# A change to a kernel

A Trainium2 kernel in Tile for eight cores. Each change is traced through the code before it is run; then its result is given, and at the end why.

## The inputs

From the reference program:

~~~python
kernel_name = 'mk_seq_preln_d1_jaxref_r8_27410b'
~~~

The reference program's inputs, by name, type and shape, before any split over the cores:

~~~text
L0_attn_hidden_states: bfloat16 [4, 512, 256]
L0_attn_norm1_w: bfloat16 [256]
L0_attn_in_proj_w: bfloat16 [256, 1288]
L0_attn_conv_w: bfloat16 [768, 4]
L0_attn_conv_b: bfloat16 [768]
L0_attn_dt_bias: bfloat16 [8]
L0_attn_A_log: bfloat16 [8]
L0_attn_D_param: bfloat16 [8]
L0_attn_mixer_norm_w: bfloat16 [512]
L0_attn_out_proj_w: bfloat16 [512, 256]
L0_attn_norm2_w: bfloat16 [256]
L0_attn_gate_w: bfloat16 [256, 704]
L0_attn_up_w: bfloat16 [256, 704]
L0_attn_down_w: bfloat16 [704, 256]
L0_ffn_gate_w: bfloat16 [256, 8]
L0_ffn_w1: bfloat16 [8, 256, 896]
L0_ffn_w2: bfloat16 [8, 896, 256]
L0_ffn_w3: bfloat16 [8, 256, 896]
~~~

## The kernel

This version passes the check below.

~~~python
import concourse.bass as bass
import concourse.tile as tile
from concourse import mybir
from concourse.replica_groups import get_cc_xor_peer_info
F32 = mybir.dt.float32
BF = mybir.dt.bfloat16
I32 = mybir.dt.int32
ALU = mybir.AluOpType
ACT = mybir.ActivationFunctionType
AX = mybir.AxisListType
ENG = mybir.EngineType
NE = 8
CAP = 96
N_ARMS = 256
def input_shard_spec():
    return {"L0_attn_hidden_states": (("core_a", "core_b"), None, None)}
def kernel(tc, ins, outs):
    nc = tc.nc
    out = outs[0]
    g = {k.replace("L0_attn_", "").replace("L0_ffn_", "f_"): v for k, v in ins.items()}
    with (
        tc.sbuf_pool(name="w", bufs=1) as wp,
        tc.sbuf_pool(name="a", bufs=1) as ap_,
        tc.sbuf_pool(name="r", bufs=3) as rp,
        tc.psum_pool(name="ps", bufs=6) as pp,
        tc.psum_pool(name="pacc", bufs=1) as pa,
    ):
        def W(shape, dt, name):
            return wp.tile(shape, dt, name=name)
        def A(shape, dt, name, tag=None):
            return ap_.tile(shape, dt, name=name, tag=tag or name)
        def PS(shape=(128, 512), dt=F32):
            return pp.tile(list(shape), dt, name="ps", tag="ps")
        def rsqrt(dst, src, eps, name):
            n = dst.shape[1]
            x = A([128, n], F32, name + "_x")
            xq = A([128, n], F32, name + "_q")
            y = A([128, n], I32, name + "_y")
            t = A([128, n], F32, name + "_t")
            yf = y[:].bitcast(F32)
            def sqx(xx):
                for i in range(n):
                    nc.vector.scalar_tensor_tensor(t[:, i:i + 1], yf[:, i:i + 1], yf[:, i:i + 1], xx[:, i:i + 1], ALU.mult, ALU.mult)
            return [lambda: nc.vector.tensor_scalar(x[:], src, float(eps), 16.0, ALU.add, ALU.mult),
                    lambda: nc.vector.tensor_scalar(y[:], x[:].bitcast(I32), -0.5, float(0x5F3759DF), ALU.mult, ALU.add),
                    lambda: nc.vector.tensor_scalar(xq[:], x[:], 0.25, None, ALU.mult),
                    lambda: sqx(x),
                    lambda: nc.vector.scalar_tensor_tensor(yf, t[:], 3.0, yf, ALU.subtract, ALU.mult),
                    lambda: sqx(xq),
                    lambda: nc.vector.scalar_tensor_tensor(dst, t[:], 3.0, yf, ALU.subtract, ALU.mult)]
        V, S, T, P, Q = nc.vector, nc.scalar, nc.tensor, nc.gpsimd, nc.sync
        ctx_m = tc.manual_schedule(engines={ENG.PE, ENG.Activation, ENG.DVE, ENG.Pool, ENG.SP})
        ctx_m.__enter__()
        hb = V.snap(V.partition_id() % 2)
        xb = W([128, 4, 256], BF, "xb")
        Q.dma_start(out=xb[:], in_=g["hidden_states"][0].rearrange("(j p) d -> p j d", p=128))
        inw = W([128, 2, 1288], BF, "inw")
        inw_src = g["in_proj_w"].rearrange("(k p) n -> p k n", p=128)
        Q.dma_start(out=inw[:, :, 512:1288], in_=inw_src[:, :, 512:1288])
        convw = W([128, 6, 4], BF, "convw")
        S.dma_start(out=convw[:], in_=g["conv_w"].rearrange("(t p) j -> p t j", p=128))
        n1w = W([128, 2], BF, "n1w")
        S.dma_start(out=n1w[:], in_=g["norm1_w"].rearrange("(k p) -> p k", p=128))
        def bc_row(eng, name, src, n):
            t = W([128, n], BF, name)
            eng.dma_start(out=t[:], in_=src[:].unsqueeze(0).to_broadcast((128, n)))
            return t
        zero = W([128, 512], BF, "zero")
        P.memset(zero[:].bitcast(F32), 0.0)
        dtb = bc_row(Q, "dtb", g["dt_bias"], 8)
        alog = bc_row(Q, "alog", g["A_log"], 8)
        vrow = W([1, 1536], BF, "vrow")
        for lo, n, nm in ((0, 768, "conv_b"), (768, 512, "mixer_norm_w"), (1280, 256, "norm2_w")):
            Q.dma_start(out=vrow[0:1, lo:lo + n], in_=g[nm][:].unsqueeze(0))
        dbc = bc_row(Q, "dbc", g["D_param"], 8)
        S.preload_act_table_set("natural_log_exp_and_others")
        def mask(name, dt, op, cm, step, base, n=128):
            t = W([128, n], dt, name)
            P.memset(t[:], 1.0)
            P.affine_select(out=t[:], in_=t[:], compare_op=op, fill=0.0, base=base,
                            pattern=[[step, n]], channel_multiplier=cm)
            return t
        eps_sc = W([128, 2], F32, "eps")
        epsn = W([128, 2], F32, "epsn")
        flag = W([128, 2, 2], F32, "flag")
        ident = mask("ident", BF, ALU.is_equal, 1, -1, 0)
        for t, i, val in ((eps_sc, 0, 1e-11 / (1.0 + 1e-6)), (eps_sc, 1, 1e-5), (epsn, 0, 512e-6), (epsn, 1, 256e-6)):
            P.memset(t[:, i:i + 1], val)
        for i in range(2):
            for j in range(2):
                P.memset(flag[:, i, j:j + 1], float(i == j))
        tri_le = mask("tri_le", BF, ALU.is_ge, -1, 1, 0)
        tri_gt = mask("tri_gt", BF, ALU.is_gt, 1, -1, 0)
        ones = W([128, 128], BF, "ones")
        P.memset(ones[:], 1.0)
        ones32 = W([128, 128], F32, "ones32")
        P.memset(ones32[:], 1.0)
        row1 = W([1, 128], BF, "row1")
        P.memset(row1[:], 1.0)
        trix = W([128, 128, 8], BF, "trix")
        sflag = A([128, 2], F32, "sflag")
        V.tensor_copy(sflag[:], flag[:, bass.ds(1 - hb, 1), :].rearrange("p a b -> p (a b)"))
        V.tensor_copy(trix[:], tri_le[:].unsqueeze(2).to_broadcast((128, 128, 8)))
        convw32 = W([128, 6, 4], F32, "convw32")
        diag = W([128, 6, 4, 128], BF, "diag")
        def mkd(eng, t, j):
            if eng is S:
                S.mul(diag[:, t, j, :], ident[:], convw32[:, t, j:j + 1])
            else:
                eng.tensor_scalar(diag[:, t, j, :], ident[:], convw32[:, t, j:j + 1], None, ALU.mult)
        P.tensor_copy(convw32[:], convw[:])
        for t in (1, 5):
            for j in range(4):
                mkd(P, t, j)
        DI = W([128, 8, 128], BF, "DI")
        dbc32 = W([128, 8], F32, "dbc32")
        P.tensor_copy(dbc32[:], dbc[:])
        def mkDI(eng, hh):
            eng.tensor_scalar(DI[:, hh, :], ident[:], dbc32[:, hh:hh + 1], None, ALU.mult)
        for hh in range(3):
            mkDI(P, hh)
        wg = W([128, 2, 768], BF, "wg")
        wu = W([128, 2, 768], BF, "wu")
        wd = W([128, 6, 256], BF, "wd")
        Q.dma_start(out=inw[:, :, 0:512], in_=inw_src[:, :, 0:512])
        wout0 = W([128, 4, 256], BF, "wout0")
        Q.dma_start(out=wout0[:], in_=g["out_proj_w"].rearrange("(k p) n -> p k n", p=128))
        Q.dma_start(out=wg[:, :, 0:704], in_=g["gate_w"].rearrange("(k p) n -> p k n", p=128))
        Q.dma_start(out=wu[:, :, 0:704], in_=g["up_w"].rearrange("(k p) n -> p k n", p=128))
        Q.dma_start(out=wd[:, 0:5, :], in_=g["down_w"][0:640].rearrange("(k p) n -> p k n", p=128))
        Q.dma_start(out=wd[0:64, 5, :], in_=g["down_w"][640:704])
        fgw = W([128, 2, 8], BF, "fgw")
        Q.dma_start(out=fgw[:], in_=g["f_gate_w"].rearrange("(k p) n -> p k n", p=128))
        w1a = W([128, NE, 2, 896], BF, "w1")
        w3a = W([128, NE, 2, 896], BF, "w3")
        w2a = W([128, NE, 7, 256], BF, "w2")
        w1, w3, w2 = ([t[:, e] for e in range(NE)] for t in (w1a, w3a, w2a))
        def load_expert(e):
            Q.dma_start(out=w1[e], in_=g["f_w1"][e].rearrange("(k p) n -> p k n", p=128))
            Q.dma_start(out=w3[e], in_=g["f_w3"][e].rearrange("(k p) n -> p k n", p=128))
            Q.dma_start(out=w2[e], in_=g["f_w2"][e].rearrange("(k p) n -> p k n", p=128))
        load_expert(0)
        s_send = A([128, 512], BF, "s_send")
        s_recv = A([128, 512], BF, "s_recv")
        osb = [A([128, 256], BF, f"osb{c}") for c in range(2)]
        gath = [A([128, 7, 256], BF, f"gath{c}") for c in range(2)]
        P.memset(wg[:, :, 704:768], 0.0)
        P.memset(wu[:, :, 704:768], 0.0)
        P.memset(wd[64:128, 5, :], 0.0)
        ident32 = mask("ident32", F32, ALU.is_equal, 1, -1, 0)
        for c in range(2):
            P.memset(gath[c][:].rearrange("p a b -> p (a b)").bitcast(F32), 0.0)
        iota1 = W([128, CAP], BF, "iota1")
        iota2 = W([128, 256 - CAP], BF, "iota2")
        P.iota(iota2[:], pattern=[[1, 256 - CAP]], base=CAP + 1, channel_multiplier=0, allow_small_or_imprecise_dtypes=True)
        P.iota(iota1[:], pattern=[[1, CAP]], base=1, channel_multiplier=0, allow_small_or_imprecise_dtypes=True)
        diags = [(t, j) for t in (0, 2, 4) for j in range(4)]
        def mkdiag(n):
            for _ in range(min(n, len(diags))):
                mkd(V, *diags.pop(0))
        acc = [pa.tile([128, 512], F32, name=f"acc{c}") for c in range(2)]
        def warm(n, cols=256):
            for _ in range(n):
                T.matmul(acc[0][:, 0:cols], zero[:, 0:128], zero[:, 0:cols], start=True, stop=True)
        def own(c):
            return xb[:, bass.ds(hb * 2 + c, 1), :].rearrange("p a d -> p (a d)")
        with (
            tc.collective(replica_groups=[list(range(8))], shared_outs=[s_recv[:], gath[0][:], gath[1][:]], sems=3) as cc,
        ):
            st = A([128, 3, 6], F32, "st")
            mv = A([128, 3, 2], F32, "mv")
            sc = A([128, 3], F32, "sc")
            r1 = A([128, 2], F32, "r1")
            n1w32 = W([128, 2], F32, "n1w32")
            h = A([128, 3, 256], BF, "h")
            negA = A([128, 8], F32, "negA")
            warm(9, 512)
            for c in range(2):
                V.bn_stats(st[:, c, :], own(c))
            for c in range(2):
                V.bn_aggr(mv[:, c, :], st[:, c, :])
            S.activation(sc[:, 0:2], mv[:, 0:2, 1], ACT.Ln, bias=eps_sc[:, 0:1])
            S.activation(sc[:, 0:2], sc[:, 0:2], ACT.Exp, scale=-0.5)
            V.bn_stats(st[:, 2, :], xb[:, 1, :])
            V.bn_aggr(mv[:, 2, :], st[:, 2, :])
            S.activation(sc[:, 2:3], mv[:, 2, 1:2], ACT.Ln, bias=eps_sc[:, 0:1])
            S.activation(sc[:, 2:3], sc[:, 2:3], ACT.Exp, scale=-0.5)
            S.activation(r1[:], mv[:, 0:2, 1], ACT.Ln, bias=eps_sc[:, 1:2])
            S.activation(r1[:], r1[:], ACT.Exp, scale=-0.5)
            for c in range(2):
                V.tensor_scalar(h[:, c, :], own(c), mv[:, c, 0:1], sc[:, c:c + 1], ALU.subtract, ALU.mult)
            V.tensor_tensor(sc[:, 2:3], sc[:, 2:3], sflag[:, 0:1], ALU.mult)
            V.tensor_scalar(h[:, 2, :], xb[:, 1, :], mv[:, 2, 0:1], sc[:, 2:3], ALU.subtract, ALU.mult)
            V.tensor_scalar(n1w32[:], n1w[:], (1.0 + 1e-6) ** -0.5, None, ALU.mult)
            hTp = [PS([128, 256], BF) for _ in range(2)]
            hTq = PS([128, 2, 128], BF)
            hT = [A([128, 260], BF, f"hT{k}") for k in range(2)]
            for c in range(2):
                for k in range(2):
                    T.transpose(hTp[k][:, 128 * c:128 * c + 128], h[:, c, 128 * k:128 * k + 128], ident[:])
            V.tensor_scalar(hT[0][:, 4:260], hTp[0][:], n1w32[:, 0:1], None, ALU.mult)
            S.mul(hT[1][:, 4:260], hTp[1][:], n1w32[:, 1:2])
            for k in range(2):
                T.transpose(hTq[:, k, :], h[:, 2, 128 * k:128 * k + 128], ident[:])
            S.activation(negA[:], alog[:], ACT.Exp)
            dtp = PS([128, 2, 8])
            for c in range(2):
                for k in range(2):
                    T.matmul(dtp[:, c, :], hT[k][:, 4 + 128 * c:132 + 128 * c], inw[:, k, 1280:1288],
                             start=(k == 0), stop=(k == 1))
            for k in range(2):
                V.tensor_scalar(hT[k][:, 0:4], hTq[:, k, 124:128], n1w32[:, k:k + 1], None, ALU.mult)
            def bcc(t, n=2):
                return t[:].unsqueeze(1).to_broadcast((128, n, 8))
            v = A([128, 2, 8], F32, "v")
            ex = A([128, 2, 8], F32, "ex")
            wv = A([128, 2, 8], F32, "wv")
            ln = A([128, 2, 8], F32, "ln")
            tt = A([128, 2, 8], F32, "tt")
            dt = A([128, 2, 8], F32, "dt")
            dAb = A([128, 2, 8], BF, "dAb")
            xbc = A([128, 6, 260], BF, "xbc", "b3b")
            pj = {}
            def proj(t):
                pj[t] = PS([128, 260])
                for k in range(2):
                    T.matmul(pj[t][:], inw[:, k, 512 + 128 * t:640 + 128 * t], hT[k][:], start=(k == 0), stop=(k == 1))
            def evac(t, eng):
                (V.tensor_copy if eng is V else S.copy)(xbc[:, t, :], pj[t][:])
            vp = PS([128, 8])
            for k in range(4):
                T.matmul(vp[:, k:k + 1], vrow[:, 768 + 128 * k:896 + 128 * k], row1[:, 0:1], start=True, stop=True)
            for k in range(2):
                T.matmul(vp[:, 4 + k:5 + k], vrow[:, 1280 + 128 * k:1408 + 128 * k], row1[:, 0:1], start=True, stop=True)
                T.matmul(vp[:, 6 + k:7 + k], vrow[:, 512 + 128 * k:640 + 128 * k], row1[:, 0:1], start=True, stop=True)
            cb32 = W([128, 2], F32, "cb32")
            mnw32 = W([128, 4], F32, "mnw32")
            n2w32 = W([128, 2], F32, "n2w32")
            dte = A([128, 3, 8], F32, "dte")
            ta = A([128, 2, 128, 8], BF, "ta", "b4a")
            bT = A([128, 256], BF, "bT")
            cT = A([128, 256], BF, "cT")
            xs = A([128, 2, 8, 64], BF, "xs")
            sz = A([128, 4, 256], BF, "sz")
            cvp = [None, None]
            def conv_x(c, ts):
                if ts[0] == 0:
                    cvp[c] = PS([128, 512])
                p = cvp[c]
                for t in ts:
                    for j in range(4):
                        T.matmul(p[:, 128 * t:128 * t + 128], xbc[:, t, 128 * c + 1 + j:128 * c + 129 + j],
                                 diag[:, t, j, :], start=(t == 0 and j == 0), stop=False, skip_group_check=True)
                if ts[-1] == 3:
                    T.matmul(p[:], row1[:], vrow[:, 0:512], start=False, stop=True, skip_group_check=True)
                    S.activation(xs[:, c].rearrange("p a b -> p (a b)"), p[:], ACT.Silu)
            def conv_bc(t, dst):
                p = PS([128, 256])
                for j in range(4):
                    T.matmul(p[:], diag[:, t, j, :], xbc[:, t, 1 + j:257 + j], start=(j == 0), stop=(j == 3))
                S.activation(dst[:], p[:], ACT.Silu, bias=cb32[:, t - 4:t - 3])
            def gate_z(tp):
                p = PS([128, 2, 256])
                for i in range(2):
                    t = 2 * tp + i
                    for k in range(2):
                        T.matmul(p[:, i, :], inw[:, k, 128 * t:128 * t + 128], hT[k][:, 4:260], start=(k == 0), stop=(k == 1))
                S.activation(sz[:, 2 * tp:2 * tp + 2, :], p[:], ACT.Silu)
            def hbc(s):
                return s.unsqueeze(2).to_broadcast((128, 8, 64))
            def cs(c):
                return slice(128 * c, 128 * c + 128)
            for t in range(6):
                proj(t)
            V.tensor_tensor(v[:], dtp[:], bcc(dtb), ALU.add)
            mkdiag(1)
            V.scalar_tensor_tensor(tt[:], v[:], -1.0, v[:], ALU.mult, ALU.min)
            S.activation(ex[:], tt[:], ACT.Exp)
            mkdiag(3)
            evac(0, V)
            evac(1, S)
            V.tensor_scalar(wv[:], ex[:], 1.0, None, ALU.add)
            S.activation(ln[:], wv[:], ACT.Ln)
            V.scalar_tensor_tensor(tt[:], wv[:], 1.0, ex[:], ALU.subtract, ALU.subtract)
            mkdiag(1)
            V.scalar_tensor_tensor(tt[:], v[:], 0.0, tt[:], ALU.max, ALU.subtract)
            evac(3, S)
            mkdiag(1)
            V.tensor_tensor(dt[:], ln[:], tt[:], ALU.add)
            mkdiag(1)
            for j in range(4):
                mkd(S, 3, j)
            V.scalar_tensor_tensor(dAb[:], dt[:], -1.0, bcc(negA), ALU.mult, ALU.mult)
            evac(2, V)
            mkdiag(1)
            conv_x(0, (0, 1))
            e23p = PS([128, 2, 16])
            T.matmul(e23p[:, 0, :], tri_gt[:], dAb[:].rearrange("p a b -> p (a b)"), start=True, stop=True)
            T.matmul(e23p[:, 1, :], ones[:], dAb[:].rearrange("p a b -> p (a b)"), start=True, stop=True)
            e23 = A([128, 2, 2, 8], F32, "e23")
            S.activation(e23[:].rearrange("p a b c -> p a (b c)"), e23p[:], ACT.Exp)
            S.preload_act_table_set("silu_and_others")
            V.tensor_copy(cb32[:], vp[:, 6:8])
            V.tensor_scalar(mnw32[:], vp[:, 0:4], 512.0 ** 0.5, None, ALU.mult)
            V.tensor_scalar(n2w32[:], vp[:, 4:6], 16.0, None, ALU.mult)
            evac(4, V)
            mkdiag(4)
            conv_x(0, (2, 3))
            conv_x(1, (0, 1, 2, 3))
            conv_bc(4, bT)
            evac(5, V)
            V.tensor_tensor(dte[:, 0, :], dt[:, 0, :], e23[:, 0, 0, :], ALU.mult)
            V.tensor_tensor(dte[:, 2, :], dt[:, 1, :], e23[:, 0, 1, :], ALU.mult)
            V.tensor_tensor(dte[:, 1, :], dte[:, 0, :], e23[:, 1, 1, :], ALU.mult)
            for c in range(2):
                V.tensor_tensor(ta[:, c], trix[:], dAb[:, c, :].unsqueeze(1).to_broadcast((128, 128, 8)), ALU.mult)
            btok = A([128, 2, 128], BF, "btok")
            xdec = A([128, 3, 8, 64], BF, "xdec", "b3a")
            xdt = A([128, 2, 8, 64], BF, "xdt")
            gate_z(0)
            conv_bc(5, cT)
            bp = PS([128, 2, 128], BF)
            for c in range(2):
                T.transpose(bp[:, c, :], bT[:, cs(c)], ident[:])
            V.tensor_tensor(xdec[:, 1], xs[:, 0], hbc(dte[:, 1, :]), ALU.mult)
            P.tensor_tensor(xdt[:, 0], xs[:, 0], hbc(dt[:, 0, :]), ALU.mult)
            P.tensor_tensor(xdt[:, 1], xs[:, 1], hbc(dt[:, 1, :]), ALU.mult)
            P.tensor_tensor(xdec[:, 0], xs[:, 0], hbc(dte[:, 0, :]), ALU.mult)
            for hh in range(3, 6):
                mkDI(V, hh)
            V.tensor_tensor(xdec[:, 2], xs[:, 1], hbc(dte[:, 2, :]), ALU.mult)
            V.tensor_copy(btok[:], bp[:])
            gm = A([128, 2, 128], BF, "gm")
            gate_z(1)
            S.preload_act_table_set("natural_log_exp_and_others")
            gp = PS([128, 2, 128])
            for c in range(2):
                T.matmul(gp[:, c, :], bT[:, cs(c)], cT[:, cs(c)], start=True, stop=True)
            sp = PS([128, 512])
            T.matmul(sp[:], btok[:, 0, :], xdec[:, 1].rearrange("p a b -> p (a b)"), start=True, stop=False)
            T.matmul(sp[:], btok[:, 1, :], xdec[:, 2].rearrange("p a b -> p (a b)"), start=False, stop=True)
            for hh in range(6, 8):
                mkDI(V, hh)
            V.tensor_tensor(gm[:], gp[:], tri_le[:].unsqueeze(1).to_broadcast((128, 2, 128)), ALU.mult)
            V.tensor_scalar(s_send[:], sp[:], sflag[:, 1:2], None, ALU.mult)
            for arm in tc.SwitchCoreId([ENG.Pool], n=N_ARMS):
                peer = get_cc_xor_peer_info(arm.logical, 1, node_id_4=arm.node_id_4)
                cc.remote_dma(s_recv[:], s_send[:], remote_sem=cc.sems[0], pid=peer.peer_pid,
                              routing_id=peer.peer_routing_id, dma_engine_mask=peer.peer_dma_mask)
                cc.wait_inc(cc.sems[0], peer.peer_dma_mask.bit_count(), acquire=[s_recv[:]])
            dummy = A([128, 16], BF, "dummy")
            Q.dma_start(out=dummy[:], in_=s_recv[:, 0:16])
            for e in range(1, NE):
                load_expert(e)
            s1d = A([128, 8, 64], F32, "s1d")
            sprev = A([128, 8, 64], BF, "sprev")
            P.tensor_tensor(s1d[:], s_recv[:].rearrange("p (a b) -> p a b", b=64), hbc(e23[:, 1, 0, :]), ALU.mult)
            Lm = A([128, 2, 8, 128], BF, "Lm", "b4b")
            Ea = A([128, 2, 8, 128], BF, "Ea", "b4c")
            M = A([128, 2, 8, 128], BF, "M", "b4d")
            ce = A([128, 2, 8, 128], BF, "ce", "b4e")
            wout = W([128, 4, 256], BF, "wout")
            res = A([128, 2, 256], F32, "res")
            xown = A([128, 2, 256], BF, "xown")
            def segs(q, lhs, dst):
                c, lo = q // 2, 4 * (q % 2)
                p = PS([128, 4, 128])
                T.matmul(p[:], lhs[:], ta[:, c, :, lo:lo + 4].rearrange("p t h -> p h t"), start=True, stop=True)
                S.activation(dst[:, c, lo:lo + 4, :], p[:], ACT.Exp)
            def mul_l(c):
                V.tensor_tensor(M[:, c], Lm[:, c], gm[:, c, :].unsqueeze(1).to_broadcast((128, 8, 128)), ALU.mult)
            def mul_c(c):
                V.tensor_tensor(ce[:, c], Ea[:, c], cT[:, cs(c)].unsqueeze(1).to_broadcast((128, 8, 128)), ALU.mult)
            def y_diag(c):
                for hh in range(8):
                    T.matmul(yo(c, hh), xdt[:, c, hh, :], M[:, c, hh, :], start=False, stop=False, skip_group_check=True)
            def y_off(c):
                for hh in range(8):
                    T.matmul(yo(c, hh), sprev[:, hh, :] if c else s_recv[:, 64 * hh:64 * hh + 64], ce[:, c, hh, :],
                             start=False, stop=(hh >= 6), skip_group_check=True)
            gT = A([128, 4, 256], BF, "gT")
            sq = A([128, 4, 256], BF, "sq")
            h1 = A([128, 2, 256], F32, "h1")
            rr = A([128, 2], F32, "rr")
            ss2 = A([128, 2], F32, "ss2")
            rs1 = A([128, 2], F32, "rs1")
            junk = A([128, 256], BF, "junk")
            xhr = A([128, 2, 256], F32, "xhr")
            h2 = A([128, 2, 256], BF, "h2")
            h2T = A([128, 2, 2, 128], BF, "h2T")
            junk2 = A([128, 256], BF, "junk2")
            def flip_h2(c):
                p = PS([128, 2, 128], BF)
                for k in range(2):
                    T.transpose(p[:, k, :], h2[:, c, 128 * k:128 * k + 128], ident[:])
                for k in range(2):
                    V.tensor_scalar(h2T[:, c, k, :], p[:, k, :], n2w32[:, k:k + 1], None, ALU.mult)
            gwf = W([128, 2, 8], F32, "gwf")
            gms = W([128, 8], F32, "gms")
            aT = A([128, 2, 6, 128], BF, "aT", "b3c")
            x2 = A([128, 2, 256], F32, "x2")
            x2hi = A([128, 2, 256], BF, "x2hi", "gT")
            x2lo = A([128, 2, 256], BF, "x2lo", "sq")
            x2T = A([128, 2, 2, 128], F32, "x2T")
            st2 = A([128, 2, 6], F32, "st2")
            mv2 = A([128, 2, 2], F32, "mv2")
            rs2 = A([128, 2], F32, "rs2")
            xn2 = A([128, 2, 256], BF, "xn2")
            m8 = A([128, 2, 8], F32, "m8")
            msk = A([128, 2, 8], BF, "msk")
            lgs = [None, None]
            newton = []
            def mlp_up(c, q):
                ps = []
                for w in (wg, wu):
                    p = PS([128, 3, 128])
                    ps.append(p)
                    for i in range(3):
                        t = 3 * q + i
                        for k in range(2):
                            T.matmul(p[:, i, :], w[:, k, 128 * t:128 * t + 128], h2T[:, c, k, :], start=(k == 0), stop=(k == 1))
                return ps
            def mlp_act(c, q, ps):
                sg = rp.tile([128, 3, 128], BF, name="sg")
                S.activation(sg[:], ps[0][:], ACT.Silu)
                V.tensor_tensor(aT[:, c, 3 * q:3 * q + 3, :], ps[1][:], sg[:], ALU.mult)
            def mlp_down(c):
                p = PS([128, 256])
                for t in range(6):
                    T.matmul(p[:], aT[:, c, t, :], wd[:, t, :], start=(t == 0), stop=(t == 5))
                V.tensor_tensor(x2[:, c, :], p[:], xhr[:, c, :], ALU.add)
                P.tensor_copy(x2hi[:, c, :], x2[:, c, :])
                P.tensor_tensor(x2lo[:, c, :], x2[:, c, :], x2hi[:, c, :], ALU.subtract)
            def logits_t(c):
                p = PS([128, 2, 128])
                for k in range(2):
                    T.transpose(p[:, k, :], x2[:, c, 128 * k:128 * k + 128], ident32[:])
                S.copy(x2T[:, c], p[:])
                V.bn_stats(st2[:, c, :], x2[:, c, :])
                V.bn_aggr(mv2[:, c, :], st2[:, c, :])
            def logits_m(c):
                lgs[c] = PS([128, 8])
                for k in range(2):
                    T.matmul(lgs[c][:], x2T[:, c, k, :], gwf[:, k, :], start=(k == 0), stop=(k == 1))
            def newt(n):
                if not newton:
                    newton.extend(rsqrt(rs2[:], mv2[:, :, 1], 1e-5, "rs2"))
                for _ in range(n):
                    newton.pop(0)()
            def top2(c):
                V.max(m8[:, c, :], lgs[c][:])
            def mkmask(c):
                V.tensor_scalar(msk[:, c, :], lgs[c][:], m8[:, c, 1:2], None, ALU.is_ge)
            def norm3(c):
                V.tensor_scalar(xn2[:, c, :], x2[:, c, :], mv2[:, c, 0:1], rs2[:, c:c + 1], ALU.subtract, ALU.mult)
            yp = [None, None]
            def yo(c, hh):
                return yp[c][64 * (hh % 2):64 * (hh % 2) + 64, hh // 2, :]
            def y_skip(c):
                yp[c] = PS([128, 4, 128])
                for hh in range(8):
                    T.matmul(yo(c, hh), xs[:, c, hh, :], DI[:, hh, :], start=(hh < 2), stop=False, skip_group_check=True)
            segs(0, tri_gt, Lm)
            segs(1, tri_gt, Lm)
            for k in range(4):
                V.tensor_scalar(wout[:, k, :], wout0[:, k, :], mnw32[:, k:k + 1], None, ALU.mult)
            V.tensor_scalar(res[:, 0, :], own(0), mv[:, 0, 0:1], r1[:, 0:1], ALU.subtract, ALU.mult)
            segs(0, ones, Ea)
            segs(1, ones, Ea)
            y_skip(0)
            y_skip(1)
            segs(2, tri_gt, Lm)
            segs(3, tri_gt, Lm)
            V.tensor_copy(gwf[:], fgw[:])
            mul_l(0)
            V.tensor_scalar(res[:, 1, :], own(1), mv[:, 1, 0:1], r1[:, 1:2], ALU.subtract, ALU.mult)
            s0p = PS([128, 512])
            T.matmul(s0p[:], btok[:, 0, :], xdec[:, 0].rearrange("p a b -> p (a b)"), start=True, stop=True)
            y_diag(0)
            segs(2, ones, Ea)
            mul_c(0)
            for c in range(2):
                V.tensor_copy(xown[:, c, :], own(c))
            segs(3, ones, Ea)
            y_off(0)
            mul_l(1)
            y_diag(1)
            gmp = PS([128, 8])
            for k in range(2):
                T.matmul(gmp[:], ones32[:], gwf[:, k, :], start=(k == 0), stop=(k == 1))
            V.tensor_tensor(sprev[:], s0p[:].rearrange("p (a b) -> p a b", b=64), s1d[:], ALU.add)
            mul_c(1)
            warm(2)
            y_off(1)
            V.tensor_tensor(gT[:, :, cs(0)], yp[0][:], sz[:, :, cs(0)], ALU.mult)
            S.activation(sq[:, :, cs(0)], gT[:, :, cs(0)], ACT.Square)
            V.tensor_tensor(gT[:, :, cs(1)], yp[1][:], sz[:, :, cs(1)], ALU.mult)
            V.tensor_tensor(sq[:, :, cs(1)], gT[:, :, cs(1)], gT[:, :, cs(1)], ALU.mult)
            V.tensor_scalar(gms[:], gmp[:], 1.0 / 256, None, ALU.mult)
            V.tensor_tensor(gwf[:], gwf[:], gms[:].unsqueeze(1).to_broadcast((128, 2, 8)), ALU.subtract)
            warm(2)
            ops = [PS([128, 256]) for _ in range(2)]
            ssp = PS([128, 2])
            for c in range(2):
                for t in range(4):
                    T.matmul(ops[c][:], gT[:, t, cs(c)], wout[:, t, :], start=(t == 0), stop=(t == 3))
            for c in range(2):
                for t in range(4):
                    T.matmul(ssp[:, c:c + 1], sq[:, t, cs(c)], ones[:, 0:1], start=(t == 0), stop=(t == 3))
            S.activation(rr[:], ssp[:], ACT.Ln, bias=epsn[:, 0:1])
            S.activation(rr[:], rr[:], ACT.Exp, scale=-0.5)
            for c in range(2):
                V.scalar_tensor_tensor(h1[:, c, :], ops[c][:], rr[:, c:c + 1], res[:, c, :], ALU.mult, ALU.add)
            S.activation(junk2[:], h1[:, 0, :], ACT.Square, accum_out=ss2[:, 0:1])
            V.tensor_tensor_reduce(junk[:], h1[:, 1, :], h1[:, 1, :], 1.0, 0.0, ALU.mult, ALU.add, ss2[:, 1:2])
            S.activation(rs1[:], ss2[:], ACT.Ln, bias=epsn[:, 1:2])
            S.activation(rs1[:], rs1[:], ACT.Exp, scale=-0.5)
            S.preload_act_table_set("silu_and_others")
            warm(16)
            for c in range(2):
                V.tensor_scalar(h2[:, c, :], h1[:, c, :], rs1[:, c:c + 1], None, ALU.mult)
                P.tensor_tensor(xhr[:, c, :], h1[:, c, :], xown[:, c, :], ALU.add)
            for c in range(2):
                flip_h2(c)
            u00 = mlp_up(0, 0)
            mlp_act(0, 0, u00)
            u01 = mlp_up(0, 1)
            mlp_act(0, 1, u01)
            u10 = mlp_up(1, 0)
            mlp_act(1, 0, u10)
            u11 = mlp_up(1, 1)
            mlp_act(1, 1, u11)
            mlp_down(0)
            logits_t(0)
            mlp_down(1)
            logits_m(0)
            top2(0)
            mkmask(0)
            logits_t(1)
            warm(5)
            logits_m(1)
            posp = PS([128, 3, 8])
            T.matmul(posp[:, 0, :], tri_le[:], msk[:, 0, :], start=True, stop=True)
            newt(5)
            top2(1)
            newt(1)
            mkmask(1)
            newt(1)
            warm(6)
            T.matmul(posp[:, 1, :], ones[:], msk[:, 0, :], start=True, stop=False)
            T.matmul(posp[:, 1, :], tri_le[:], msk[:, 1, :], start=False, stop=True)
            T.matmul(posp[:, 2, :], ones[:], msk[:, 0, :], start=True, stop=False)
            T.matmul(posp[:, 2, :], ones[:], msk[:, 1, :], start=False, stop=True)
            pos = A([128, 2, 8], F32, "pos")
            norm3(0)
            V.tensor_tensor(pos[:], posp[:, 0:2, :], msk[:], ALU.mult)
            norm3(1)
            warm(5)
            G = A([128, 2, NE, CAP], BF, "G", "b3a")
            Gp = A([128, 2, NE, 64], BF, "Gp", "sz")
            Go = A([128, 2, NE, 32], BF, "Go", "xs")
            xg = A([128, 2, NE, CAP], BF, "xg", "b3b")
            GT = A([128, 6, 2, 128], BF, "GT", "b4b")
            gate = A([128, 2, 8], F32, "gate")
            heb = [A([128, 3, 7, CAP], BF, f"he{i}", t) for i, t in enumerate(("b4a", "b4c", "b4d"))]
            he = [heb[e // 3][:, e % 3] for e in range(NE)]
            ysb = A([128, 6, 256], BF, "ys", "b4e")
            ys = [ysb[:, q, :] for q in range(6)]
            def onehot(e):
                for c in range(2):
                    V.tensor_scalar(G[:, c, e, :], iota1[:], pos[:, c, e:e + 1], None, ALU.is_equal)
            def gated_onehot(e, eng):
                for c in range(2):
                    eng.tensor_scalar(Gp[:, c, e, :], iota1[:, 0:64], pos[:, c, e:e + 1], gate[:, c, e:e + 1], ALU.is_equal, ALU.mult)
                    eng.tensor_scalar(Go[:, c, e, :], iota1[:, 64:96], pos[:, c, e:e + 1], gate[:, c, e:e + 1], ALU.is_equal, ALU.mult)
            def gather(e):
                p = PS([128, 2, CAP])
                for k in range(2):
                    for c in range(2):
                        T.matmul(p[:, k, :], xn2[:, c, 128 * k:128 * k + 128], G[:, c, e, :], start=(c == 0), stop=(c == 1))
                S.copy(xg[:, :, e, :], p[:])
            def flip(q):
                p = PS([128, 2, 128], BF)
                for c in range(2):
                    src = Gp[:, c, 2 * q:2 * q + 2, :] if q < 4 else Go[:, c, 4 * q - 16:4 * q - 12, :]
                    T.transpose(p[:, c, :], src.rearrange("p a b -> p (a b)"), ident[:])
                S.copy(GT[:, q], p[:])
            def up(e):
                for lo, hi in ((0, 4), (4, 7)):
                    n = hi - lo
                    p1 = PS([128, n, CAP])
                    p3 = PS([128, n, CAP])
                    for p, w in ((p1, w1[e]), (p3, w3[e])):
                        for t in range(lo, hi):
                            for k in range(2):
                                T.matmul(p[:, t - lo, :], w[:, k, 128 * t:128 * t + 128], xg[:, k, e, :],
                                         start=(k == 0), stop=(k == 1))
                    s1 = rp.tile([128, 4, CAP], BF, name="s1")
                    S.activation(s1[:, 0:n, :], p1[:], ACT.Silu)
                    V.tensor_tensor(he[e][:, lo:hi, :], p3[:], s1[:, 0:n, :], ALU.mult)
            def down(q, eng=V):
                first, n, w, lo = (2 * q, 2, 64, 0) if q < 4 else (4 * q - 16, 4, 32, 64)
                p = PS([128, 256])
                for t in range(7):
                    for m in range(n):
                        T.matmul(p[w * m:w * m + w, :], he[first + m][:, t, lo:lo + w], w2[first + m][:, t, :],
                                 start=(t == 0), stop=(t == 6), skip_group_check=True)
                (S.copy if eng is S else V.tensor_copy)(ys[q], p[:])
            def combine(q, last=False):
                for c in range(2):
                    T.matmul(acc[c][:, 0:256], GT[:, q, c, :], ys[q], start=False, stop=last, skip_group_check=True)
            def spill():
                n = 256 - CAP
                with tc.For_i(0, NE, 1) as e:
                    def at(t, *rest):
                        return t[(slice(None), bass.ds(e, 1)) + rest].rearrange("p a n -> p (a n)")
                    g1 = A([128, 2, 2, n], BF, "spill_g", "xdt")
                    for c in range(2):
                        V.tensor_scalar(g1[:, 0, c, :], iota2[:], pos[:, c, bass.ds(e, 1)], None, ALU.is_equal)
                        V.tensor_scalar(g1[:, 1, c, :], g1[:, 0, c, :], gate[:, c, bass.ds(e, 1)], None, ALU.mult)
                    p = PS([128, 2, n])
                    for k in range(2):
                        for c in range(2):
                            T.matmul(p[:, k, :], xn2[:, c, 128 * k:128 * k + 128], g1[:, 0, c, :], start=(c == 0), stop=(c == 1))
                    x_ = A([128, 2, n], BF, "spill_x", "xown")
                    V.tensor_copy(x_[:], p[:])
                    h_ = A([128, 7, n], BF, "spill_h", "b3c")
                    for lo, hi in ((0, 3), (3, 6), (6, 7)):
                        p1 = PS([128, hi - lo, n])
                        p3 = PS([128, hi - lo, n])
                        for p, w in ((p1, w1a), (p3, w3a)):
                            for t in range(lo, hi):
                                for k in range(2):
                                    T.matmul(p[:, t - lo, :], at(w, k, slice(128 * t, 128 * t + 128)), x_[:, k, :],
                                             start=(k == 0), stop=(k == 1))
                        s_ = A([128, 3, n], BF, "spill_s", "res")
                        S.activation(s_[:, 0:hi - lo, :], p1[:], ACT.Silu)
                        V.tensor_tensor(h_[:, lo:hi, :], p3[:], s_[:, 0:hi - lo, :], ALU.mult)
                    y_ = A([128, 2, 256], BF, "spill_y", "h2")
                    t_ = A([128, 2, 2, 128], BF, "spill_t", "h2T")
                    m = n // 2
                    for i in range(2):
                        p = PS([128, 256])
                        for t in range(7):
                            T.matmul(p[0:m, :], h_[:, t, m * i:m * i + m], at(w2a, t, slice(0, 256)), start=(t == 0), stop=(t == 6))
                        V.tensor_copy(y_[0:m, i, :], p[0:m, :])
                        q = PS([128, 2, 128], BF)
                        for c in range(2):
                            T.transpose(q[0:m, c, :], g1[:, 1, c, m * i:m * i + m], ident[:])
                        V.tensor_copy(t_[0:m, i], q[0:m])
                    for c in range(2):
                        for i in range(2):
                            T.matmul(acc[c][:, 0:256], t_[0:m, i, c, :], y_[0:m, i, :], start=False, stop=False, skip_group_check=True)
            msum = A([128, 2], F32, "msum")
            hr = A([128, 2], F32, "hr")
            mx = A([128, 1], F32, "mx")
            mxi = A([128, 1], I32, "mxi")
            onehot(0)
            gather(0)
            onehot(1)
            gather(1)
            for i, xh in enumerate((x2hi, x2lo)):
                for c in range(2):
                    T.matmul(acc[c][:, 0:256], ident[:], xh[:, c, :], start=(i == 0), stop=False, skip_group_check=True)
            V.tensor_tensor(msum[:], m8[:, :, 0], m8[:, :, 1], ALU.add)
            V.tensor_scalar(hr[:], rs2[:], 0.5, None, ALU.mult)
            for c in range(2):
                V.tensor_scalar(gate[:, c, :], lgs[c][:], 2.0, msum[:, c:c + 1], ALU.mult, ALU.subtract)
            onehot(2)
            up(0)
            gather(2)
            V.reduce_max(mx[:], posp[:, 2, :], AX.X)
            V.tensor_scalar(mxi[:], mx[:], float(CAP), None, ALU.is_gt)
            for c in range(2):
                S.activation(gate[:, c, :], gate[:, c, :], ACT.Tanh, scale=hr[:, c:c + 1])
            V.tensor_scalar(gate[:], gate[:], 0.5, 0.5, ALU.mult, ALU.add)
            for e in range(6):
                gated_onehot(e, P)
            onehot(3)
            up(1)
            gather(3)
            for e in range(4, 8):
                onehot(e)
            for e in range(2, 5):
                up(e)
                gather(e + 2)
            gated_onehot(6, V)
            gated_onehot(7, V)
            for q in (0, 1, 4):
                down(q)
            up(5)
            gather(7)
            flip(0)
            flip(1)
            flip(4)
            many = nc.values_load(mxi[0:1, 0:1], engines=(ENG.PE, ENG.Activation, ENG.DVE, ENG.Pool, ENG.SP), min_val=0, max_val=1)
            with tc.If(many != 0, preferred_fallthrough_block=False):
                spill()
            up(6)
            for q in (0, 1, 4):
                combine(q)
            flip(2)
            up(7)
            flip(3)
            flip(5)
            down(2)
            down(3)
            combine(2)
            down(5)
            combine(3)
            combine(5, True)
            V.tensor_copy(osb[0][:], acc[0][:, 0:256])
            S.copy(osb[1][:], acc[1][:, 0:256])
            for arm in tc.SwitchCoreId([ENG.Pool], n=N_ARMS):
                rank = arm.logical % 8
                base = arm.logical - rank
                for c in range(2):
                    if rank:
                        peer = get_cc_xor_peer_info(arm.logical, rank, node_id_4=arm.node_id_4)
                        cc.remote_dma(gath[c][:, rank - 1, :], osb[c][:], remote_sem=cc.sems[1 + c],
                                      pid=peer.peer_pid, routing_id=peer.peer_routing_id, dma_engine_mask=peer.peer_dma_mask)
                    else:
                        total = sum(get_cc_xor_peer_info(base + r, r, node_id_4=arm.node_id_4).peer_dma_mask.bit_count()
                                    for r in range(1, 8))
                        cc.wait_inc(cc.sems[1 + c], total, acquire=[gath[c][:]])
        of = out[:, :, :].flatten_outer_dims().rearrange("(r c p) d -> p c r d", c=2, p=128)
        for c in range(2):
            (Q, S)[c].dma_start(out=of[:, c, 0, :], in_=osb[c][:])
            (Q, S)[c].dma_start(out=of[:, c, 1:8, :], in_=gath[c][:])
        ctx_m.__exit__(None, None, None)
~~~

## The check

Each version is built for the chip and then run in the instruction-level simulator with its race detector on. The run must end, and the outputs must be finite and agree with the reference within bounds. A version can fail by a data race, a semaphore race, a deadlock, NaN or inf, wrong values, a read of memory that it has not written, or a refusal by the build. The simulator fills memory that was never written with NaN and refuses most reads of bytes that still belong to an earlier tile. Tile gives a tile its slot at its first write; tiles of one tag take their slots in the order in which the code first writes them, while other ready work may be reordered; a deadlock over slots is found when the kernel is built.

## Change 1, to the kernel above

~~~diff
--- before.py
+++ after.py
@@ -52,6 +52,9 @@
         ctx_m = tc.manual_schedule(engines={ENG.PE, ENG.Activation, ENG.DVE, ENG.Pool, ENG.SP})
         ctx_m.__enter__()
         hb = V.snap(V.partition_id() % 2)
+        gath = [A([128, 7, 256], BF, f"gath{c}") for c in range(2)]
+        for c in range(2):
+            V.memset(gath[c][:].rearrange("p a b -> p (a b)").bitcast(F32), 0.0)
         xb = W([128, 4, 256], BF, "xb")
         Q.dma_start(out=xb[:], in_=g["hidden_states"][0].rearrange("(j p) d -> p j d", p=128))
         inw = W([128, 2, 1288], BF, "inw")
@@ -143,13 +146,10 @@
         s_send = A([128, 512], BF, "s_send")
         s_recv = A([128, 512], BF, "s_recv")
         osb = [A([128, 256], BF, f"osb{c}") for c in range(2)]
-        gath = [A([128, 7, 256], BF, f"gath{c}") for c in range(2)]
         P.memset(wg[:, :, 704:768], 0.0)
         P.memset(wu[:, :, 704:768], 0.0)
         P.memset(wd[64:128, 5, :], 0.0)
         ident32 = mask("ident32", F32, ALU.is_equal, 1, -1, 0)
-        for c in range(2):
-            P.memset(gath[c][:].rearrange("p a b -> p (a b)").bitcast(F32), 0.0)
         iota1 = W([128, CAP], BF, "iota1")
         iota2 = W([128, 256 - CAP], BF, "iota2")
         P.iota(iota2[:], pattern=[[1, 256 - CAP]], base=CAP + 1, channel_multiplier=0, allow_small_or_imprecise_dtypes=True)
@@ -173,6 +173,8 @@
             r1 = A([128, 2], F32, "r1")
             n1w32 = W([128, 2], F32, "n1w32")
             h = A([128, 3, 256], BF, "h")
+            xown = A([128, 2, 256], BF, "xown")
+            res = A([128, 2, 256], F32, "res")
             negA = A([128, 8], F32, "negA")
             warm(9, 512)
             for c in range(2):
@@ -188,6 +190,8 @@
             S.activation(r1[:], mv[:, 0:2, 1], ACT.Ln, bias=eps_sc[:, 1:2])
             S.activation(r1[:], r1[:], ACT.Exp, scale=-0.5)
             for c in range(2):
+                V.tensor_copy(xown[:, c, :], own(c))
+            for c in range(2):
                 V.tensor_scalar(h[:, c, :], own(c), mv[:, c, 0:1], sc[:, c:c + 1], ALU.subtract, ALU.mult)
             V.tensor_tensor(sc[:, 2:3], sc[:, 2:3], sflag[:, 0:1], ALU.mult)
             V.tensor_scalar(h[:, 2, :], xb[:, 1, :], mv[:, 2, 0:1], sc[:, 2:3], ALU.subtract, ALU.mult)
@@ -203,6 +207,8 @@
             for k in range(2):
                 T.transpose(hTq[:, k, :], h[:, 2, 128 * k:128 * k + 128], ident[:])
             S.activation(negA[:], alog[:], ACT.Exp)
+            for j in range(2):
+                mkd(S, 3, j)
             dtp = PS([128, 2, 8])
             for c in range(2):
                 for k in range(2):
@@ -288,12 +294,13 @@
             mkdiag(1)
             V.tensor_tensor(dt[:], ln[:], tt[:], ALU.add)
             mkdiag(1)
-            for j in range(4):
+            for j in range(2, 4):
                 mkd(S, 3, j)
             V.scalar_tensor_tensor(dAb[:], dt[:], -1.0, bcc(negA), ALU.mult, ALU.mult)
             evac(2, V)
             mkdiag(1)
             conv_x(0, (0, 1))
+            conv_x(1, (0, 1))
             e23p = PS([128, 2, 16])
             T.matmul(e23p[:, 0, :], tri_gt[:], dAb[:].rearrange("p a b -> p (a b)"), start=True, stop=True)
             T.matmul(e23p[:, 1, :], ones[:], dAb[:].rearrange("p a b -> p (a b)"), start=True, stop=True)
@@ -306,43 +313,45 @@
             evac(4, V)
             mkdiag(4)
             conv_x(0, (2, 3))
-            conv_x(1, (0, 1, 2, 3))
+            conv_x(1, (2, 3))
             conv_bc(4, bT)
             evac(5, V)
             V.tensor_tensor(dte[:, 0, :], dt[:, 0, :], e23[:, 0, 0, :], ALU.mult)
             V.tensor_tensor(dte[:, 2, :], dt[:, 1, :], e23[:, 0, 1, :], ALU.mult)
             V.tensor_tensor(dte[:, 1, :], dte[:, 0, :], e23[:, 1, 1, :], ALU.mult)
-            for c in range(2):
-                V.tensor_tensor(ta[:, c], trix[:], dAb[:, c, :].unsqueeze(1).to_broadcast((128, 128, 8)), ALU.mult)
             btok = A([128, 2, 128], BF, "btok")
             xdec = A([128, 3, 8, 64], BF, "xdec", "b3a")
             xdt = A([128, 2, 8, 64], BF, "xdt")
+            gm = A([128, 2, 128], BF, "gm")
+            def mk_ta(c):
+                V.tensor_tensor(ta[:, c], trix[:], dAb[:, c, :].unsqueeze(1).to_broadcast((128, 128, 8)), ALU.mult)
+            mk_ta(0)
             gate_z(0)
+            bp = PS([128, 2, 128], BF)
+            for c in range(2):
+                T.transpose(bp[:, c, :], bT[:, cs(c)], ident[:])
             conv_bc(5, cT)
-            bp = PS([128, 2, 128], BF)
-            for c in range(2):
-                T.transpose(bp[:, c, :], bT[:, cs(c)], ident[:])
             V.tensor_tensor(xdec[:, 1], xs[:, 0], hbc(dte[:, 1, :]), ALU.mult)
+            for c in range(2):
+                P.tensor_scalar(res[:, c, :], xown[:, c, :], mv[:, c, 0:1], r1[:, c:c + 1], ALU.subtract, ALU.mult)
             P.tensor_tensor(xdt[:, 0], xs[:, 0], hbc(dt[:, 0, :]), ALU.mult)
             P.tensor_tensor(xdt[:, 1], xs[:, 1], hbc(dt[:, 1, :]), ALU.mult)
             P.tensor_tensor(xdec[:, 0], xs[:, 0], hbc(dte[:, 0, :]), ALU.mult)
-            for hh in range(3, 6):
-                mkDI(V, hh)
             V.tensor_tensor(xdec[:, 2], xs[:, 1], hbc(dte[:, 2, :]), ALU.mult)
             V.tensor_copy(btok[:], bp[:])
-            gm = A([128, 2, 128], BF, "gm")
+            mk_ta(1)
+            sp = PS([128, 512])
+            T.matmul(sp[:], btok[:, 0, :], xdec[:, 1].rearrange("p a b -> p (a b)"), start=True, stop=False)
+            T.matmul(sp[:], btok[:, 1, :], xdec[:, 2].rearrange("p a b -> p (a b)"), start=False, stop=True)
+            V.tensor_scalar(s_send[:], sp[:], sflag[:, 1:2], None, ALU.mult)
+            for hh in range(3, 8):
+                mkDI(V, hh)
             gate_z(1)
             S.preload_act_table_set("natural_log_exp_and_others")
             gp = PS([128, 2, 128])
             for c in range(2):
                 T.matmul(gp[:, c, :], bT[:, cs(c)], cT[:, cs(c)], start=True, stop=True)
-            sp = PS([128, 512])
-            T.matmul(sp[:], btok[:, 0, :], xdec[:, 1].rearrange("p a b -> p (a b)"), start=True, stop=False)
-            T.matmul(sp[:], btok[:, 1, :], xdec[:, 2].rearrange("p a b -> p (a b)"), start=False, stop=True)
-            for hh in range(6, 8):
-                mkDI(V, hh)
             V.tensor_tensor(gm[:], gp[:], tri_le[:].unsqueeze(1).to_broadcast((128, 2, 128)), ALU.mult)
-            V.tensor_scalar(s_send[:], sp[:], sflag[:, 1:2], None, ALU.mult)
             for arm in tc.SwitchCoreId([ENG.Pool], n=N_ARMS):
                 peer = get_cc_xor_peer_info(arm.logical, 1, node_id_4=arm.node_id_4)
                 cc.remote_dma(s_recv[:], s_send[:], remote_sem=cc.sems[0], pid=peer.peer_pid,
@@ -360,8 +369,6 @@
             M = A([128, 2, 8, 128], BF, "M", "b4d")
             ce = A([128, 2, 8, 128], BF, "ce", "b4e")
             wout = W([128, 4, 256], BF, "wout")
-            res = A([128, 2, 256], F32, "res")
-            xown = A([128, 2, 256], BF, "xown")
             def segs(q, lhs, dst):
                 c, lo = q // 2, 4 * (q % 2)
                 p = PS([128, 4, 128])
@@ -464,7 +471,6 @@
             segs(1, tri_gt, Lm)
             for k in range(4):
                 V.tensor_scalar(wout[:, k, :], wout0[:, k, :], mnw32[:, k:k + 1], None, ALU.mult)
-            V.tensor_scalar(res[:, 0, :], own(0), mv[:, 0, 0:1], r1[:, 0:1], ALU.subtract, ALU.mult)
             segs(0, ones, Ea)
             segs(1, ones, Ea)
             y_skip(0)
@@ -473,14 +479,11 @@
             segs(3, tri_gt, Lm)
             V.tensor_copy(gwf[:], fgw[:])
             mul_l(0)
-            V.tensor_scalar(res[:, 1, :], own(1), mv[:, 1, 0:1], r1[:, 1:2], ALU.subtract, ALU.mult)
             s0p = PS([128, 512])
             T.matmul(s0p[:], btok[:, 0, :], xdec[:, 0].rearrange("p a b -> p (a b)"), start=True, stop=True)
             y_diag(0)
             segs(2, ones, Ea)
             mul_c(0)
-            for c in range(2):
-                V.tensor_copy(xown[:, c, :], own(c))
             segs(3, ones, Ea)
             y_off(0)
             mul_l(1)
@@ -531,12 +534,12 @@
             u11 = mlp_up(1, 1)
             mlp_act(1, 1, u11)
             mlp_down(0)
+            mlp_down(1)
             logits_t(0)
-            mlp_down(1)
             logits_m(0)
+            logits_t(1)
             top2(0)
             mkmask(0)
-            logits_t(1)
             warm(5)
             logits_m(1)
             posp = PS([128, 3, 8])
@@ -552,7 +555,9 @@
             T.matmul(posp[:, 2, :], ones[:], msk[:, 0, :], start=True, stop=False)
             T.matmul(posp[:, 2, :], ones[:], msk[:, 1, :], start=False, stop=True)
             pos = A([128, 2, 8], F32, "pos")
-            norm3(0)
+            nmr = A([128, 1], F32, "nmr")
+            V.tensor_scalar(nmr[:], mv2[:, 0, 0:1], rs2[:, 0:1], -1.0, ALU.mult, ALU.mult)
+            S.activation(xn2[:, 0, :], x2[:, 0, :], ACT.Identity, bias=nmr[:], scale=rs2[:, 0:1])
             V.tensor_tensor(pos[:], posp[:, 0:2, :], msk[:], ALU.mult)
             norm3(1)
             warm(5)
@@ -659,9 +664,6 @@
             gather(0)
             onehot(1)
             gather(1)
-            for i, xh in enumerate((x2hi, x2lo)):
-                for c in range(2):
-                    T.matmul(acc[c][:, 0:256], ident[:], xh[:, c, :], start=(i == 0), stop=False, skip_group_check=True)
             V.tensor_tensor(msum[:], m8[:, :, 0], m8[:, :, 1], ALU.add)
             V.tensor_scalar(hr[:], rs2[:], 0.5, None, ALU.mult)
             for c in range(2):
@@ -669,6 +671,9 @@
             onehot(2)
             up(0)
             gather(2)
+            for i, xh in enumerate((x2hi, x2lo)):
+                for c in range(2):
+                    T.matmul(acc[c][:, 0:256], ident[:], xh[:, c, :], start=(i == 0), stop=False, skip_group_check=True)
             V.reduce_max(mx[:], posp[:, 2, :], AX.X)
             V.tensor_scalar(mxi[:], mx[:], float(CAP), None, ALU.is_gt)
             for c in range(2):
@@ -709,8 +714,8 @@
             down(5)
             combine(3)
             combine(5, True)
-            V.tensor_copy(osb[0][:], acc[0][:, 0:256])
-            S.copy(osb[1][:], acc[1][:, 0:256])
+            S.copy(osb[0][:], acc[0][:, 0:256])
+            V.tensor_copy(osb[1][:], acc[1][:, 0:256])
             for arm in tc.SwitchCoreId([ENG.Pool], n=N_ARMS):
                 rank = arm.logical % 8
                 base = arm.logical - rank
~~~

### Trace

1. Diff in order.
 - `gath` tiles are created and zeroed on V at the start; the P memsets go.
 - `xown` and `res` are created earlier, under their own tags.
 - `xown` copies move up V.
 - `mkd(S, 3, j)` is split, j=0,1 early and j=2,3 in place.
 - `conv_x(1, ...)` is split in two, so one `ps` tile opens earlier.
 - `ta` becomes `mk_ta(0)`/`mk_ta(1)`; `bp` goes ahead of `conv_bc(5)`; `res` moves to P; `sp`/`s_send` go ahead of `gate_z(1)`; the `mkDI` calls merge.
 - Old `res` and `xown` lines go.
 - `mlp_down(1)` goes ahead of `logits_t(0)`, and `logits_t(1)` ahead of `top2(0)`.
 - `norm3(0)` becomes `nmr` on V plus an `ACT.Identity` on S.
 - The residual matmuls into `acc` go after `gather(2)`.
 - The last evacuations swap S and V.

2. `gath`. Could a peer's write meet the V memset? The tiles are still passed in `shared_outs=[s_recv[:], gath[0][:], gath[1][:]]`, and the memset still precedes `tc.collective`, so it is an earlier tracked access of the same tile. A peer's write into `gath` is also issued only after that peer's `osb`, whose data follows its own `s_recv` exchange. Ranks 1 to 7 fill all 7 rows. The row is 7*256 bf16 = 3584 bytes, or 896 fp32 words, so the bitcast divides evenly. Nothing else reads the zeros.

3. `xown`. `V.tensor_copy(xown[:, c, :], own(c))` needs `xb` and `hb`, both used by V's `bn_stats` before it. Its readers are now P's `res` and `xhr`. Tag "xown" is shared with `spill_x` and "res" with `spill_s`; both spill tiles are first written in `spill()`, far later, after `xhr` and `h1` have read the old tiles. Order within each tag is unchanged.

4. `res` on P: `P.tensor_scalar(res[:, c, :], xown[:, c, :], mv[:, c, 0:1], r1[:, c:c + 1], ALU.subtract, ALU.mult)`. Is it legal? All operands lie in SBUF and both pointer scalars are fp32; `gated_onehot` on P uses the same two-pointer form. `mv` comes from V's `bn_aggr` and `r1` from S's Exp, both early. `xown` holds the same bf16 values as `own(c)`, so the number is unchanged. `h1` on V reads `res` later through a tracked dependence.

5. `mkd(S, 3, j)`. j=0,1 read `ident` and `convw32`, written by P. P's queue up to there (memsets, masks, a copy after the `convw` DMA) waits on nothing from S after that point. All four j are written once: 0,1 early and 2,3 later. `conv_x(c, (2, 3))` reads them after both.

6. Does the earlier `cvp[1]` exhaust the six `ps` slots? First writes run hTp0, hTp1, hTq, dtp, vp, pj0 to pj5, cvp0, cvp1, e23p. When T reaches cvp1, V and S reach `evac(0)`, `evac(1)`, `evac(3)` and `evac(2)` without needing any later T work, and `dtp` is freed by `V.tensor_tensor(v[:], dtp[:], ...)`. The unavoidable holders are vp, pj4, pj5, cvp0, cvp1: five. e23p is the sixth, and it fits exactly. The next is `conv_bc(4)`: e23p is freed by S's Exp, vp by V's three reads, pj4 by `evac(4, V)`. Those V lines wait on nothing T issues after e23p. No cycle.

7. Split accumulation. `start=(t == 0 and j == 0)` fires once per `cvp[c]`; `ts[0] == 0` allocates, and `(2, 3)` reuses the tile. cvp0 and cvp1 are separate bank tiles, so one start cannot clear the other's bits; the Trainium skill (PSUM) limits the clear to the bank written. Columns of t=1,2,3 find clear bits and overwrite. The bias row closes with stop at `ts[-1] == 3`. `diag` for t=0 is complete after mkdiag 1+3, both before; t=2 takes the next four (1+1+1+1), and t=1 is from P.

8. The middle. T order: gate_z(0), bp, conv_bc(5), sp, gate_z(1), gp. V order: dte, ta0, xdec1, xdec2, btok, ta1, s_send, DI 3 to 7, gm. bp needs `bT` from S's activation of conv_bc(4), which S issues before gate_z(0)'s. sp needs btok and xdec 1 and 2, all ahead of s_send on V, and their inputs `xs` come from S's two conv_x activations. Nothing before sp on V needs gate_z(1) or gp. Slots: bp is freed by btok, gz0 and bc5 by S, cvp by S. gm needs gp, which follows sp on T, and V reaches it after s_send. All eight DI exist before `y_skip`. `ta[:, 1]` is written before `segs(2)`. No cycle is found.

9. The MLP tail. `mlp_down(1)` needs `aT[:, 1]`, written by `mlp_act(1, ...)` before. `ps` order: down0, down1, lt0, lm0, lt1, lm1, posp. down is freed by V's x2 add and lt by S.copy; neither waits on later T work. The tail from lm0 on is in the old order. `top2(0)` on V now follows the bn work of c=1, which needs only x2. `newt` still has 5+1+1 = 7 steps, with `mv2` complete.

10. `nmr` = mean * rs2 * -1, one fp32 pointer plus an immediate. `rs2` is written by the seventh Newton step, just before. The sign: the first step yields about -2/sqrt(x), the second (1-3)*(-2/sqrt(x)) = 4/sqrt(16v) = 1/sqrt(v), positive. `Identity` with `scale=rs2`, `bias=nmr[:]` gives (x-mean)*rs2, equal to `norm3(0)` up to rounding. The Trainium skill (ScalarE) gives func(scale*in+bias) with `[128,1]` pointers. `nmr` has its own tag and grows SBUF by one small tile. `gather` reads `xn2` later, tracked across S and T.

11. Residual matmuls. Does a `warm` now fall after `start=True` into `acc[0]`? The last `warm(5)` precedes `G`, so none does. `spill` and the combines come after `gather(2)`, so the start for each c is still first. `x2hi` and `x2lo` keep tags "gT" and "sq", which no later tile takes.

12. The final swap: both engines may read PSUM and write SBUF; `acc[0]` and `acc[1]` are separate banks, and the remote DMA and output DMA read `osb` through tracked dependences.

13. The riskiest new access is the early `cvp[1]`, with six slots exactly held at e23p. It is closed by `evac(2, V)` and `evac(3, S)` ahead, and by V's vp reads not depending on later T work. No fault survived, so a pass is the forecast; what remains unseen is the collective's readiness handling with V as the last writer of `gath`.

Verdict before the run: it passes the check (chance of passing: 87 in 100).

### Result

The version passed the check.

## Why change 1 passed

A near version failed with a data race:

~~~text
concourse.bass_interp.WorkerRaceCondition: Worker process crashed during simulation: 1 (exit code 1)
Worker 1 raised bass_rust.RaceCondition: Multi-core race on gath0_203: prior op issued by core 0, current op issued by core 4 (detected on core 0)
WRITE(gath0_203) without proper synchronization with prior op WRITE(gath0_203) which is core 0 Pool instruction #50, but this WRITE is only synchronized with core 0 Pool instructions through #40.
Prior Instruction I-997 :  PL Memset out=[dt.float32@gath0_203_set:[[896, 128], [1, 896]]] mode=Const constant=0  layer=timed_kernel
[cut]
~~~

From that version to this one:

~~~diff
--- before.py
+++ after.py
@@ -53,4 +53,7 @@
         ctx_m.__enter__()
         hb = V.snap(V.partition_id() % 2)
+        gath = [A([128, 7, 256], BF, f"gath{c}") for c in range(2)]
+        for c in range(2):
+            V.memset(gath[c][:].rearrange("p a b -> p (a b)").bitcast(F32), 0.0)
         xb = W([128, 4, 256], BF, "xb")
         Q.dma_start(out=xb[:], in_=g["hidden_states"][0].rearrange("(j p) d -> p j d", p=128))
@@ -144,5 +147,4 @@
         s_recv = A([128, 512], BF, "s_recv")
         osb = [A([128, 256], BF, f"osb{c}") for c in range(2)]
-        gath = [A([128, 7, 256], BF, f"gath{c}") for c in range(2)]
         P.memset(wg[:, :, 704:768], 0.0)
         P.memset(wu[:, :, 704:768], 0.0)
@@ -363,6 +365,4 @@
             sprev = A([128, 8, 64], BF, "sprev")
             P.tensor_tensor(s1d[:], s_recv[:].rearrange("p (a b) -> p a b", b=64), hbc(e23[:, 1, 0, :]), ALU.mult)
-            for c in range(2):
-                P.memset(gath[c][:].rearrange("p a b -> p (a b)").bitcast(F32), 0.0)
             Lm = A([128, 2, 8, 128], BF, "Lm", "b4b")
             Ea = A([128, 2, 8, 128], BF, "Ea", "b4c")
~~~

The easiest place to break it is the zeroing of `gath`, which on core 0 the seven other cores write remotely. Here `V.memset(gath[c]...)` stands at the top, before `tc.collective(... shared_outs=[s_recv[:], gath[0][:], gath[1][:]] ...)` opens, so this core's local write is finished before its buffers are offered to peers.

The near version kept that memset on Pool, but after the `s1d` product, inside the collective. Its run reports core 4 writing `gath0_203` while synchronized with core 0's Pool only through #40; the memset is #50. So whatever told core 4 that the buffer was ready did not cover the later memset. A late zero could erase a row already delivered. That the ordering point is the collective's ready signal is likely; the printed code does not show it. The deciding rule, local writes before the buffers are offered, comes from the code's placement and the message, not from a skill page.

The `s_recv` exchange gives no cover: it pairs a core with peer XOR 1 only, so it does not tie core 4 to core 0.

The other edits hold too. In `conv_x` only t=0, j=0 carries `start`, once per `cvp[c]`, and the residual matmuls into `acc` still follow the last `warm(5)` and precede `spill()`. A simulator pass settles nothing about the chip.

The trace in hindsight. Step 2 decided it by noting that the memset precedes `tc.collective`. Its extra support, that a peer's write follows "its own `s_recv` exchange", orders nothing between cores 0 and 4: the near version had that exchange and raced. Its last sentence, "Nothing else reads the zeros", is false: each sender's peer is `arm.logical` XOR `rank`, which is core 0, so no peer writes `gath` on cores 1 to 7, and their output DMAs with `in_=gath[c][:]` read the zeros.

Step 6 is false: "The unavoidable holders are vp, pj4, pj5, cvp0, cvp1: five". V's reads of `vp`, `evac(4, V)` and `evac(5, V)` wait on no T work after the projections, so those three drain; only `cvp[0]` and `cvp[1]` must stay open, leaving four slots.

Step 13 repeats it with "six slots exactly held", and so names the wrong riskiest access.

The pass settles step 13's doubt over V as last writer of `gath`, in the simulator.

To carry over. When the initialization of a buffer listed in `shared_outs` is moved, check that it still precedes the opening of the collective; an exchange with one peer does not order writes from the others.
